# A change to a kernel

A Trainium2 kernel in raw Bass. Each change is traced through the code before it is run; then its result is given, and at the end why.

## The inputs

From the reference program:

~~~python
kernel_name = 'mk_flamingo_gated_d4_seqx_r8_b4f111'
~~~

The reference program's inputs, by name, type and shape:

~~~text
x: float32 [16, 128, 128]
ctx_1024: float32 [16, 128, 128]
mask_BxS2_bk0: bool [16, 128]
mask_Bx1xSxS2_ik1: int32 [16, 1, 128, 128]
mask_Bx1x1xS2_ik0: int32 [16, 1, 1, 128]
g_xattn: float32 [4]
g_ffn: float32 [4]
L0_xattn_ln_x_g: float32 [128]
L0_xattn_ln_x_b: float32 [128]
L0_xattn_ln_l_g: float32 [128]
L0_xattn_ln_l_b: float32 [128]
L0_xattn_q_gamma: float32 [64]
L0_xattn_k_gamma: float32 [64]
L0_xattn_W_q: float32 [128, 128]
L0_xattn_W_kv: float32 [128, 256]
L0_xattn_W_out: float32 [128, 128]
L0_xattn_b_out: float32 [128]
L0_ffn_gate_weight: float32 [16, 128]
L0_ffn_expert_up: float32 [16, 128, 64]
L0_ffn_expert_down: float32 [16, 64, 128]
L0_ffn_shared_up: float32 [128, 256]
L0_ffn_shared_down: float32 [256, 128]
L1_xattn_Wq: float32 [128, 1024]
L1_xattn_Wk: float32 [128, 1024]
L1_xattn_Wv: float32 [128, 1024]
L1_xattn_Wo: float32 [1024, 128]
L1_xattn_bo: float32 [128]
L1_ffn_W_fc: float32 [512, 128]
L1_ffn_b_fc: float32 [512]
L1_ffn_A_fc: float32 [16, 128]
L1_ffn_B_fc: float32 [512, 16]
L1_ffn_W_proj: float32 [128, 512]
L1_ffn_b_proj: float32 [128]
L1_ffn_A_proj: float32 [16, 512]
L1_ffn_B_proj: float32 [128, 16]
L2_xattn_Wq: float32 [128, 128]
L2_xattn_bq: float32 [128]
L2_xattn_Wk: float32 [128, 128]
L2_xattn_bk: float32 [128]
L2_xattn_Wv: float32 [128, 128]
L2_xattn_bv: float32 [128]
L2_xattn_Wo: float32 [128, 128]
L2_xattn_bo: float32 [128]
L2_ffn_gate_w: float32 [8, 128]
L2_ffn_expert_w: float32 [8, 128, 128]
L2_ffn_expert_b: float32 [8, 128]
L2_ffn_combine_w: float32 [128, 128]
L3_xattn_wq: float32 [128, 128]
L3_xattn_bq: float32 [128]
L3_xattn_wk: float32 [128, 128]
L3_xattn_bk: float32 [128]
L3_xattn_wv: float32 [128, 128]
L3_xattn_bv: float32 [128]
L3_xattn_wo: float32 [128, 128]
L3_xattn_bo: float32 [128]
L3_ffn_gate_weight: float32 [32, 128]
L3_ffn_e_score_correction_bias: float32 [32]
L3_ffn_experts_gate_up: float32 [32, 128, 128]
L3_ffn_experts_down: float32 [32, 128, 64]
L3_ffn_shared_gate_w: float32 [128, 128]
L3_ffn_shared_up_w: float32 [128, 128]
L3_ffn_shared_down_w: float32 [128, 128]
~~~

## The kernel

This version passes the check below. Parts that the changes do not touch are left out, as marked.

~~~python
import concourse.bass as bass
from concourse import mybir
from contextlib import ExitStack
F32 = mybir.dt.float32
BF16 = mybir.dt.bfloat16
I32 = mybir.dt.int32
U8 = mybir.dt.uint8
ALU = mybir.AluOpType
ACT = mybir.ActivationFunctionType
AX = mybir.AxisListType
P = 128
NB = 16
T = NB * P
GB = 4
NG = NB // GB
GT = GB * P
# ... lines 17 to 23 left out
C_EB = C_BFC + 4
# ... lines 25 to 31 left out
class Kernel:
    def __init__(self, nc, ctx, dram, out):
        self.nc, self.ctx, self.dram, self.out = nc, ctx, dram, out
        self.psum = ctx.enter_context(nc.psum_tensor("psum", [P, 8, 512], F32))
        self.bank = [self.psum[:, i, :] for i in range(8)]
        sb = self.sb
        self.x = sb("x", [P, T])
        self.xnt = sb("xnt", [P, T])
        self.ctx_tok = sb("ctx_tok", [P, T])
        self.ctxt = sb("ctxt", [P, T])
        self.big = [sb(f"big{i}", [P, T]) for i in range(3)]
        self.negb = sb("negb", [P, T])
        self.mask16 = self.negb[:, 0:T // 2].bitcast(BF16)
        self.ident = sb("ident", [P, P])
        self.headmask8 = sb("headmask8", [P, 16])
        self.headmask4 = sb("headmask4", [P, 4])
        self.ones8 = sb("ones8", [P, 4, 32])
        self.ident16 = sb("ident16", [P, P], BF16)
        self.gated_bo = sb("gated_bo", [P, 5, P])
        self.pick8 = sb("pick8", [P, 8])
        self.pick = sb("pick", [P, 8, P], BF16)
        self.mask3i = sb("mask3i", [P, 2 * P], I32)
        self.mask3f = sb("mask3f", [P, 2, 2 * P])
        self.mask3p = sb("mask3p", [P, 3, 2 * P], BF16)
        self.mask3 = sb("mask3", [P, 2 * P], BF16)
        self.cols = sb("cols", [P, NCOL])
        self.rows = sb("rows", [P, NROW])
        self.gate = sb("gate", [P, 8])
        self.minus_half = sb("minus_half", [P, NB])
        self.mv = sb("mv", [P, NB * 2])
        self.rstd = sb("rstd", [P, 5 * NB])
        self.mask0 = sb("mask0", [1, T], U8)
        self.floor = sb("floor", [P, 1])
        self.mask2 = sb("mask2", [P, T], I32)
        self.w = {}
        self.sels = sb("sels", [P, 2048], BF16)
        self.combt = sb("combt", [P, T], BF16)
        self.chosen = self.mask2[0:32, :].bitcast(F32)
        self.own = []
        self.work = sb("work", [P, 13 * 1024])
    def sb(self, name, shape, dt=F32):
        return self.ctx.enter_context(self.nc.sbuf_tensor(name, shape, dt))
    def sem(self, name):
        one = self.nc.alloc_semaphore(name)
        self.own.append(one)
        return one
    def stages(self, *makers):
# ... lines 79 to 84 stand in the diff
                in_turn([one.tensor(pe) for one in made])
            @block.scalar
            def _(act):
                in_turn([one.scalar(act) for one in made])
            @block.vector
            def _(dve):
                in_turn([one.vector(dve) for one in made])
            @block.gpsimd
            def _(pool):
                in_turn([one.gpsimd(pool) for one in made])
            @block.sync
            def _(sp):
                in_turn([one.sync(sp) for one in made])
        numbers = sorted(one.num for one in self.own)
        with self.nc.Block() as block:
            @block.gpsimd
            def _(pool):
                first = numbers[0]
                for n, after in zip(numbers, numbers[1:] + [None]):
                    if after != n + 1:
                        pool.sem_clear(range(first, n + 1))
                        first = after
# ... lines 107 to 110 left out
    def turned_masks(self):
        spare = self.mask2[:, :].bitcast(BF16)
        return self.mask16, self.negb[:, T // 2:].bitcast(BF16), spare[:, 0:T], spare[:, T:]
    def turn_full_mask(self, sp, set_up, turned):
        sp.wait_ge(set_up, 1)
        for g, to in enumerate(self.turned_masks()[1:], 1):
            at = 32 * g
            sp.dma_start(to[0:P - at, :], self.mask16[at:, :]).then_inc(turned, 16)
            sp.dma_start(to[P - at:, :], self.mask16[0:at, :]).then_inc(turned, 16)
    def full_mask_rows(self, b, g):
        mask = self.turned_masks()[g]
        for r in range(4):
            of, to = slice(32 * r, 32 * r + 32), (r + g) % 4
            yield slice(32 * to, 32 * to + 32), self.ident16[of, of], mask[of, b * P:(b + 1) * P]
# ... lines 125 to 141 left out
        dve.sem_inc(done, 1)
    def key_mask_rows(self, b, g):
        r = slice(32 * g, 32 * g + 32)
        yield slice(0, P), self.pick[r, b % 8, :], self.mask3[r, b // 8 * P:(b // 8 + 1) * P]
# ... lines 146 to 154 stand in the diff
            next(one)
        next(one)
        if n + 1 < len(programs):
            next(programs[n + 1])
        for _ in one:
            raise AssertionError("a program yields twice")
class Arena:
    def __init__(self, k, at=0):
        self.k, self.at = k, at
# ... lines 164 to 187 left out
def load_weights(k, sp, layers):
    for s in layers:
        for dst, src in weights_of_layer(k, s):
            sp.dma_start(dst, src).then_inc(k.late[s], 16)
def place_weights(k):
# ... lines 193 to 196 left out
    k.late = {s: k.sem(f"weights{s}_loaded") for s in range(4)}
    k.late_count = {s: 16 * len(list(weights_of_layer(k, s))) for s in range(4)}
    k.loaded = {n: k.sem(n + "_loaded") for n in ("x", "second_x", "ctx", "second_ctx", "first", "mask", "xt", "ctxt", "rows")}
def first_loads(k, sp):
# ... lines 201 to 207 left out
    sp.dma_start(k.ctx_tok[:, 0:half], d["ctx"][:, 0:half]).then_inc(k.loaded["ctx"], 16)
    sp.dma_start(k.ctx_tok[:, half:T], d["ctx"][:, half:T]).then_inc(k.loaded["second_ctx"], 16)
    sp.dma_start(k.xnt[:, :], d["xt"]).then_inc(k.loaded["xt"], 16)
# ... lines 211 to 213 left out
def constants(k, pool, made):
    pool.memset(k.ident[:, :], 0.0).then_inc(made, 1)
    pool.memset(k.headmask8[:, :], 1.0).then_inc(made, 1)
    pool.memset(k.ones8[:, :, :], 0.0).then_inc(made, 1)
    pool.memset(k.minus_half[:, :], -0.5)
    pool.wait_ge(made, 3)
    pool.affine_select(out=k.ident[:, :], in_=k.ident[:, :], compare_op=ALU.not_equal, fill=1.0,
                       base=0, pattern=[[-1, P]], channel_multiplier=1).then_inc(made, 1)
    m = k.headmask8[:, :]
    pool.affine_select(out=m, in_=m, compare_op=ALU.is_ge, fill=0.0, base=0, pattern=[[-8, 16]],
                       channel_multiplier=1).then_inc(made, 1)
    pool.wait_ge(made, 5)
    pool.affine_select(out=m, in_=m, compare_op=ALU.is_ge, fill=0.0, base=7, pattern=[[8, 16]],
                       channel_multiplier=-1).then_inc(made, 1)
# ... lines 228 to 230 left out
class NormalisedTail:
    def __init__(self, k, a, S, out, per):
        self.k, self.S, self.out, self.per = k, S, out, per
        self.xn = a.take(2 * P * per, "p (n c) -> p n c", n=2)
        self.mv = k.mv[:, :].rearrange("p (b two) -> p b two", two=2)
        self.var, self.r, self.t, self.nr, self.nm = (k.rstd[:, n * NB:(n + 1) * NB] for n in range(5))
        self.links = 0
    def link(self, pool, ins):
        self.links += 1
        ins.then_inc(self.S["chain"], 1)
        pool.wait_ge(self.S["chain"], self.links)
    def root(self, pool, n):
        S, of = self.S, slice(n * self.per, (n + 1) * self.per)
        var, r, t, nr, nm = (one[:, of] for one in (self.var, self.r, self.t, self.nr, self.nm))
        pool.wait_ge(S["stated"], 2 * (n + 1) * self.per)
# ... lines 246 to 252 left out
        pool.tensor_tensor(nm, self.mv[:, of, 0], nr, ALU.mult).then_inc(S["root"], 1)
    def scale(self, act, n):
        S = self.S
        act.wait_ge(S["root"], n + 1)
        if n >= 2:
            act.wait_ge(S["turned"], n - 1)
        for i in range(self.per):
            b = n * self.per + i
# ... lines 261 to 266 stand in the diff
        if n:
            pe.wait_ge(S["kept"], n)
        for i in range(self.per):
            mm = pe.transpose(self.out(n)[:, i * P:(i + 1) * P], self.xn[:, n % 2, i * P:(i + 1) * P],
                              self.k.ident[:, :])
        mm.then_inc(S["turned"], 1)
    def keep(self, act, n):
        S, w = self.S, self.per * P
        act.wait_ge(S["turned"], n + 1)
        act.activation(self.k.xnt[:, n * w:(n + 1) * w], self.out(n)[:, 0:w], ACT.Copy)\
           .then_inc(S["kept"], 1)
def latent_attention(k):
    nc, bank, psum = k.nc, k.bank, k.psum
# ... lines 280 to 286 left out
    var, std, root, t, far = (a.take(2 * NB) for _ in range(5))
# ... lines 288 to 296 left out
    wq, wkv, wo = (k.w[n] for n in ("wq0", "wkv0", "wo0"))
    mask = k.negb[0:1, :].bitcast(BF16)[:, 0:(NB + 1) * P].rearrange("p (b c) -> p b c", c=P)
    S = {n: k.sem("a0_" + n) for n in
         ("ident", "made", "mask", "gained", "centred", "set", "stats", "rooted", "gates", "fixed", "proj", "put", "sq",
# ... lines 301 to 307 stand in the diff
        return root_step(p) + (2 if p < 5 else 1)
    def slot(n):
        n %= 9
        return k.big[n // 3][:, n % 3 * 640:n % 3 * 640 + 640]
# ... lines 312 to 316 left out
    def tensor(pe):
        def weights():
            pe.wait_ge(S["gained"], 6)
            pe.wait_ge(S["made"], 1)
# ... lines 321 to 325 left out
        def project(n):
            of = slice(n * P, (n + 1) * P)
# ... lines 328 to 330 left out
            elif n >= 2:
                pe.wait_ge(S["put"], n - 1)
# ... lines 333 to 335 left out
            else:
                pe.wait_ge(S["put"], n)
# ... lines 338 to 347 left out
        def score(n):
            if n == 0:
                pe.wait_ge(S["mask"], 3)
                pe.wait_ge(S["made"], 4)
# ... lines 352 to 361 left out
        def turn_weights(n):
# ... lines 363 to 367 left out
            elif n == NB - 1:
# ... lines 369 to 372 left out
        def gather(n):
            pe.wait_ge(S["pt"], n + 1)
            if n:
                pe.wait_ge(S["added"], n)
# ... lines 377 to 381 left out
            mm.then_inc(S["pv"], 1)
        def out(n):
            pe.wait_ge(S["o"], n + 1)
            pe.wait_ge(S["put"], min(NB, n + 7))
            if n == 0:
                pe.wait_ge(S["fixed"], 1)
            for h in range(2):
                r, y = slice(64 * h, 64 * h + 64), (bank[2][:, 256:384], bank[7][:, P:2 * P])[h]
                mm = pe.matmul(y, ot[r, n % 2, :], wo[r, :], start=True, stop=True)
            mm.then_inc(S["out"], 1)
# ... lines 392 to 399 stand in the diff
                turn_weights(s - 6)
            if 0 <= s - 7 < NB:
# ... lines 402 to 407 stand in the diff
                gather(s - 6)
            for p in range(NB // 2 - 1):
# ... lines 410 to 415 stand in the diff
            act.wait_ge(k.loaded["first"], 48)
            act.wait_ge(S["ident"], 6)
            for at, w, gain in ((0, wkv[:, P:2 * P], "ln_l_g"), (P, wq[:, :], "ln_l_g"), (2 * P, wkv[:, 0:P], "ln_l_g"),
                                (3 * P, wkv[:, :], "ln_x_g")):
                act.activation(gained[:, at:at + w.shape[1]], w, ACT.Copy, scale=k.col(gain)).then_inc(S["gained"], 1)
            for n, name in enumerate(("ln_l_b", "ln_x_b")):
                act.activation(shifts[:, n, :], k.ident[:, :], ACT.Identity, scale=0.0, bias=k.col(name))\
# ... lines 423 to 429 left out
        def square(n):
            act.wait_ge(S["put"], n + 1)
# ... lines 432 to 434 left out
        def exponential(n):
# ... lines 436 to 439 left out
            for h in range(2):
                ins = act.activation(prob[:, n % 2, 256 * h:256 * h + 256], bank[4 + h][:, 0:256], ACT.Exp,
                                     scale=norm[:, 6 * n + h:6 * n + h + 1], bias=shift[:, n % 2, h:h + 1],
                                     accum_out=rsum[:, n % 2, h:h + 1])
            ins.then_inc(S["exp"], 1)
        def keep_weights(n):
            act.wait_ge(S["pturn"], n + 1)
            if n >= 2:
                act.wait_ge(S["pv"], n - 1)
            act.activation(probt[:, n % 2, :], bank[6][:, :], ACT.Copy).then_inc(S["pt"], 1)
        def keep_turned(n):
# ... lines 451 to 455 left out
            act.activation(qt[:, n % 2, :], bank[3][:, 0:P], ACT.Copy, scale=k.col("q_gamma"))
            act.activation(kt[:, n % 2, :], bank[3][:, P:3 * P], ACT.Copy).then_inc(S["tq"], 1)
        def keep_gathered(n):
            act.wait_ge(S["pv"], n + 1)
# ... lines 460 to 465 left out
        act.activation(mask[:, 0:NB, :].rearrange("p b c -> p (b c)"), k.mask0[:, :], ACT.Identity, scale=-MASKED,
                       bias=k.floor[0:1, :]).then_inc(S["mask"], 1)
# ... lines 468 to 470 left out
        act.activation(k.gate[:, :], k.rows[:, R_G:R_G + 8], ACT.Tanh).then_inc(S["gates"], 1)
        yield
        for s in range(STEPS):
# ... lines 474 to 481 stand in the diff
                keep_turned(s - 4)
            if 0 <= s - 5 < NB:
                exponential(s - 5)
            if 0 <= s - 6 < NB:
                keep_weights(s - 6)
                keep_gathered(s - 6)
# ... lines 488 to 494 stand in the diff
        def link(ins):
            stats[0] += 1
            ins.then_inc(S["stats"], 1)
            dve.wait_ge(S["stats"], stats[0])
        def masks():
            dve.wait_ge(S["ident"], 6)
            dve.tensor_scalar(centre, k.ident[:, :], 1.0 / P, None, ALU.subtract).then_inc(S["made"], 1)
            dve.tensor_reduce(k.headmask4[:, :], k.headmask8[:, :].rearrange("p (g i) -> p i g", g=4), AX.X,
                              ALU.add).then_inc(S["made"], 1)
            dve.tensor_reduce(k.pick8[:, :], k.ident[:, :].rearrange("p (m j) -> p j m", j=8), AX.X, ALU.add)\
               .then_inc(S["made"], 1)
            dve.wait_ge(S["made"], 3)
            dve.tensor_copy(k.pick[:, :, :], k.pick8[:, :].unsqueeze(2).broadcast_to([P, 8, P])).then_inc(S["made"], 1)
        def roots():
            for n in range(2 * NB):
                if n % 8 == 0:
                    dve.wait_ge(k.loaded[("x", "second_x", "ctx", "second_ctx")[n // 8]], 16)
                src, b = (k.x, k.ctx_tok)[n // NB], n % NB
                ins = dve.bn_stats(bn[:, n, :], src[:, b * P:(b + 1) * P])
            link(ins)
# ... lines 515 to 538 left out
        def put(n):
# ... lines 540 to 542 left out
            if n >= 9:
                dve.wait_ge(S["pv"], n - 8)
            dve.scalar_tensor_tensor(out=slot(n)[:, 0:384], in0=bank[n % 2][:, 0:384], scalar=root[:, n:n + 1],
                                     in1=own_b, op0=ALU.mult, op1=ALU.add)
            dve.scalar_tensor_tensor(out=slot(n)[:, 384:640], in0=bank[2][:, 0:256],
                                     scalar=root[:, NB + n:NB + n + 1], in1=other_b, op0=ALU.mult, op1=ALU.add)\
               .then_inc(S["put"], 1)
# ... lines 550 to 564 left out
        def residual_of(n):
# ... lines 566 to 573 left out
            dve.scalar_tensor_tensor(out=xb, in0=bank[7][:, P:2 * P], scalar=rinv[:, n % 2, 1:2], in1=xb, op0=ALU.mult,
                                     op1=ALU.add).then_inc(S["added"], 1)
            dve.wait_ge(S["added"], n + 1)
# ... lines 577 to 582 left out
        for s in range(STEPS):
# ... lines 584 to 588 left out
                residual_of(s - 7)
            if 0 <= s - 6 < NB:
                total(s - 6)
            if s < NB:
# ... lines 593 to 598 stand in the diff
        def link(ins):
            done[0] += 1
            ins.then_inc(S["rms"], 1)
            pool.wait_ge(S["rms"], done[0])
        def norms(p):
            of = slice(12 * p, 12 * p + 12)
# ... lines 605 to 615 left out
        def biased(g):
            xg = k.x[:, g * GT:(g + 1) * GT].rearrange("p (b c) -> p b c", b=GB)
# ... lines 618 to 640 left out
    def ready(eng, g):
        eng.wait_ge(S["kept"], 2 * g + 2)
    return Stage(tensor, scalar, vector, gpsimd, sync, ready)
def small_head_attention(k, prev, tag, sub, names, bias_q, bias_k, bv, bo, mask_rows, set_mask, weights_of, selectors,
                         turn_mask=None):
    nc, bank, psum = k.nc, k.bank, k.psum
# ... lines 647 to 661 left out
    scale = 8.0 ** -0.5
    S = {n: k.sem(f"{tag}_" + n) for n in
         (*(("rotated",) if turn_mask else ()), "setup", "stepped", "zero", "proj", "k", "q", "v", "km", "vp", "score", "max", "sub", "exp", "turn", "pt", "pv",
          "ones", "kept_pv", "token", "inv", "on", "back", "ot", "out", "added", "stated", "xb", "sel", "chain", "root", "normed", "turned", "kept")}
    after = NormalisedTail(k, a, S, lambda n: bank[4], 2)
# ... lines 667 to 678 left out
    def tensor(pe):
# ... lines 680 to 725 left out
        def gather(b):
# ... lines 727 to 737 left out
            mm.then_inc(S["pv"], 1)
# ... lines 739 to 756 left out
        def out(b):
            pe.wait_ge(S["ot"], b + 1)
            if b:
                pe.wait_ge(S["added"], b)
            pe.matmul(bank[7][:, 0:P], ot[:, b % 2, :], wo[:, :], start=True, stop=True)\
              .then_inc(S["out"], 1)
        pe.wait_ge(k.late[weights_of], k.late_count[weights_of])
# ... lines 764 to 808 left out
    def gpsimd(pool):
# ... lines 810 to 825 left out
        for b in range(NB + 1):
            if 0 < b < NB:
                keys(b)
            if b:
# ... lines 830 to 832 left out
                if m >= 2:
                    pool.wait_ge(S["pv"], m - 1)
# ... lines 835 to 850 left out
    def scalar(act):
        def evict(g, which, src):
            if which == 0:
                act.activation(kt[:, g % 2, :], src[:, :], ACT.Identity, bias=bias_k).then_inc(S["k"], 1)
# ... lines 855 to 867 left out
        def keep_gathered(b):
            act.wait_ge(S["pv"], b + 1)
# ... lines 870 to 904 left out
    def vector(dve):
        gate = k.gate[:, sub:sub + 1]
        def residual_of(b):
# ... lines 908 to 912 left out
            dve.scalar_tensor_tensor(out=xb, in0=bank[7][:, 0:P], scalar=gate, in1=xb, op0=ALU.mult,
                                     op1=ALU.add).then_inc(S["added"], 1)
            dve.wait_ge(S["added"], b + 1)
# ... lines 916 to 927 left out
        dve.wait_ge(k.late[weights_of], k.late_count[weights_of])
# ... lines 929 to 955 left out
    def ready(eng, g):
        eng.wait_ge(S["kept"], 2 * g + 2)
# ... lines 958 to 963 left out
def wide_attention(k, prev, tag, out_t, loads):
    nc, bank, psum, sub = k.nc, k.bank, k.psum, 2
# ... lines 966 to 977 left out
    S = {n: k.sem(f"{tag}_" + n) for n in
         ("xb", "fill", "fillv", "kq", "v", "score", "max", "sub", "exp", "sum", "inv", "norm", "turn",
          "pt", "pv", "ot", "out", "read", "stated", "chain", "root", "normed", "turned", "kept")}
    after = NormalisedTail(k, a, S, lambda n: bank[7], 1)
    U = 2 * NB
    def tokens(u):
# ... lines 984 to 990 left out
    def sync(sp):
        prev.over(sp)
        sp.wait_ge(k.late[2], k.late_count[2])
        for dst, src in loads:
            sp.dma_start(dst[:, :], src).then_inc(k.late[3], 16)
# ... lines 996 to 998 left out
    def tensor(pe):
# ... lines 1000 to 1036 left out
        def gather(u, half):
# ... lines 1038 to 1052 left out
            mm.then_inc(S["pv"], 1)
# ... lines 1054 to 1068 left out
        for u in range(U + 2):
            ahead = u + 1 < U
# ... lines 1071 to 1143 left out
    def scalar(act):
        def evict(u, n, src):
# ... lines 1146 to 1149 left out
            else:
                act.activation(qt[:, u % 2, at], src[:, :], ACT.Copy, scale=0.125).then_inc(S["kq"], 1)
# ... lines 1152 to 1158 left out
        def keep_gathered(u, half):
            act.wait_ge(S["pv"], 2 * u + half + 1)
# ... lines 1161 to 1165 left out
        for u in range(U + 1):
            ahead, behind = u + 1 < U, u >= 1
# ... lines 1168 to 1250 left out
    def ready(eng, g):
        eng.wait_ge(S["kept"], GB * (g + 1))
# ... lines 1253 to 1261 left out
class Route:
    NONE, MARK = -3e38, 3e38
    def __init__(self, k, a, tag, E, groups, top_groups, top, kind, gate_w, rbias=None, factor=1.0, spread=False, at=6):
        self.turns = [(0, False), (0, True), (1, True), (2, True), (3, False)] if spread else \
            [(g, False) for g in range(NG)]
        self.spread, self.at = spread, at
        self.k, self.E, self.G, self.top_groups, self.top = k, E, groups, top_groups, top
        self.kind, self.gate_w, self.rbias, self.factor = kind, gate_w, rbias, factor
        def take(n, words=NB):
            return a.take(words * n, "p (t e) -> p t e", t=words)
        self.st = a.take(GT)
        self.s, self.w, self.low = take(E), take(E), take(E)
        self.base = take(E) if rbias is not None else self.s
        self.v = take(E + 8 - top)
        self.rep = take(E + 8 - top)
        if groups:
            spare = 8 - top_groups if groups >= 8 else 0
            self.gsc, self.grep = take(groups + spare), take(groups + spare)
            self.gmask = take(groups)
            self.tmp = [take(groups) for _ in range(4)]
        self.tot, self.best = a.take(NB), take(8)
        self.parts = a.take((3 * NB * E + 1) // 2).bitcast(BF16).rearrange("p (t q e) -> p t q e", t=NB, q=3)
        self.S = {n: k.sem(f"{tag}_" + n) for n in
                  ("logit", "st", "turn", "chain", "shift", "exp", "parts", "turn2", "comb", "stored")}
    def logits(self, pe, prev, groups):
        k, S = self.k, self.S
# ... lines 1288 to 1293 left out
        k, S = self.k, self.S
# ... lines 1295 to 1299 left out
        k, S, rows = self.k, self.S, 3 * self.E
# ... lines 1301 to 1313 left out
        k, S = self.k, self.S
# ... lines 1315 to 1321 left out
        k, S, rows = self.k, self.S, 3 * self.E
# ... lines 1323 to 1330 left out
    def choose(self, dve):
        k, S, E, G, best = self.k, self.S, self.E, self.G, self.best
# ... lines 1333 to 1335 left out
        def link(ins):
            done[0] += 1
            ins.then_inc(S["chain"], 1)
# ... lines 1339 to 1341 left out
        def mark(marked, val, n, count):
            for b in range(NB):
                ins = dve.max(best[:, b, :], val[:, b, 0:n])
# ... lines 1345 to 1347 left out
            for b in range(NB):
                ins = dve.match_replace(marked[:, b, :], best[:, b, :], val[:, b, :], self.MARK)
            link(ins)
        def ranked(val, out, count, cmp, rank):
            for e in range(G):
                ins = dve.memset(rank[:, :, e:e + 1], float(G - 1 - e))
# ... lines 1354 to 1365 left out
        for c in range(GB):
            ins = dve.tensor_copy(s[:, c::GB, :], k.bank[5][:, c * P:(c + 1) * P]
# ... lines 1368 to 1380 left out
        else:
# ... lines 1382 to 1401 left out
            for b in range(0, NB, 4):
                ins = dve.tensor_tensor(v[:, b:b + 4, 0:E].rearrange("p t (g s) -> p t g s", s=gs),
                                        q[:, b:b + 4], self.gmask[:, b:b + 4, :].unsqueeze(3)
                                        .broadcast_to([P, 4, G, gs]), ALU.mult)
            link(ins)
# ... lines 1407 to 1412 left out
            link(dve.tensor_scalar(tot, tot, self.factor, None, ALU.mult))
            link(dve.tensor_tensor(w, w, wide(tot, E), ALU.mult))
        link(dve.tensor_copy(parts[:, :, 0, :], w))
        link(dve.tensor_tensor(low, w, parts[:, :, 0, :], ALU.subtract))
# ... lines 1417 to 1423 stand in the diff
    LAG = 4 if one_down else 2
    ROOT, NORM, TURN = lags
    routed = routing is not None
    second = tiles[0][2] is not None
# ... lines 1428 to 1430 left out
    H = J if one_down else 3
    h3 = a.take(H * GT, "p (n c) -> p n c", n=H) if routed else None
    by_dma, WR = routed and r.spread, 4
    spread = a.take(WR * GT, "p (n c) -> p n c", n=WR) if by_dma else None
    landed = [k.sem(f"{tag}_weights{n}") for n in range(WR)] if by_dma else None
    sent = [n for n in range(8, N - J) if n % J < J - 1] if by_dma else []
    selected = [n for n in range(N) if tiles[n % J][3] is not None and n not in sent]
    u = a.take(2 * GT, "p (n c) -> p n c", n=2) if second else None
    if not last_sub:
        tail = Arena(k, TAIL_AT)
        xn = tail.take(2 * GT, "p (n c) -> p n c", n=2)
        bn, mv = tail.take(6 * GB, "p (b c) -> p b c", b=GB), tail.take(2 * NB, "p (b c) -> p b c", b=NB)
        var, rstd, t, minus, shift = (tail.take(NB) for _ in range(5))
    q = requantise(k, a, bank[3]) if requantise else None
    R = ahead + 3
# ... lines 1446 to 1452 stand in the diff
    names += ["biased"] if bias is not None else []
    names += ["stored"] if last_sub else ["stated", "aggr", "chain", "rstd", "normed", "turned", "kept"]
    S = {n: k.sem(f"{tag}_" + n) for n in names}
    weighted = [t[3] is not None for t in tiles]
    W = sum(weighted)
    def made(n):
        return n // J * W + sum(weighted[:n % J + 1])
    weighted_tiles = [n for n in range(N) if weighted[n % J]]
    up_banks = (bank[0], bank[1], bank[3]) if one_down else (bank[0], bank[1])
    B = len(up_banks)
    head = head or B
    y = (bank[6], bank[6] if second else bank[2])
# ... lines 1465 to 1471 stand in the diff
                eng.wait_ge(S["made"], made(n - R))
            else:
                eng.wait_ge(S["down"], n - R + 1)
    def last(g):
        return (g + 1) * J - 1 + LAG
    def tail_at(m, late):
        for g in range(NG):
            if m == (last(NG - 2) + late + g if joint and late and g < NG - 1 else last(g) + late):
# ... lines 1480 to 1500 stand in the diff
                c = selected.index(n)
                pe.wait_ge(r.S["comb"], r.turns.index((g, False)) + 1)
                if c >= 2:
                    pe.wait_ge(S["made"], made(selected[c - 2]))
                pe.matmul(bank[4 + c % 2][:, :], tiles[j][3], k.combt[:, g * GT:(g + 1) * GT],
                          start=True, stop=True).then_inc(S["sel"], 1)
        def down(n):
            g, j = divmod(n, J)
            if one_down:
# ... lines 1510 to 1512 left out
                if j == 1 and g >= 2:
                    pe.wait_ge(S["added"], g - 1)
                for b in range(GB):
                    mm = pe.matmul(y[g % 2][:, b * P:(b + 1) * P], h3[:, (n - 1) % H, b * P:(b + 1) * P], tiles[j][4],
                                   start=j == 1 and b == 0, stop=j == J - 1, skip_group_check=True)
                mm.then_inc(S["down"], 1)
                return
            if weighted[j]:
                pe.wait_ge(S["made"], made(n))
                h = h3[:, (made(n) - 1) % H, :]
            else:
                wait_ready(pe, n)
                h = ring[n % R]
            if j == 0 and g >= (1 if second else 2):
                pe.wait_ge(S["added"], g if second else g - 1)
            for b in range(GB):
                mm = pe.matmul(y[g % 2][:, b * P:(b + 1) * P], h[:, b * P:(b + 1) * P], tiles[j][4],
                               start=j == 0 and b == 0, stop=j == J - 1,
                               skip_group_check=True)
            mm.then_inc(S["down"], 1)
        def turn(g):
            pe.wait_ge(S["normed"], g + 1)
            if g:
                pe.wait_ge(S["kept"], g)
            for b in range(GB):
                mm = pe.transpose(turned[:, b * P:(b + 1) * P], xn[:, g % 2, b * P:(b + 1) * P],
                                  k.ident[:, :])
            mm.then_inc(S["turned"], 1)
        if routed:
# ... lines 1542 to 1563 stand in the diff
                r.turn_back(pe, m)
            if 0 <= m - LAG < N:
                down(m - LAG)
            if m == N - 1 + LAG:
                yield
            if not last_sub and (g := tail_at(m, TURN)) is not None:
                turn(g)
            if q is not None:
                q.tensor(pe, m)
    def scalar(act):
        def activate(n):
            j = n % J
            act.wait_ge(S["up"], n + 1)
            wait_free(act, n)
            act.activation(ring[n % R], up_banks[n % B][:, :], function,
                           bias=tiles[j][1] if tiles[j][1] is not None else 0.0).then_inc(S["act"], 1)
            if second:
                act.wait_ge(S["up2"], n + 1)
                if n >= 2:
                    act.wait_ge(S["prod"], n - 1)
                act.activation(u[:, n % 2, :], bank[2 + n % 2][:, :], ACT.Copy).then_inc(S["second"], 1)
        def scale_group(g):
            act.wait_ge(S["rstd"], g + 1)
            if g >= 2:
                act.wait_ge(S["turned"], g - 1)
            for b in range(GB):
                at = g * GB + b
# ... lines 1591 to 1597 stand in the diff
            r.scores(act)
        for n in range(head, ahead):
# ... lines 1600 to 1605 stand in the diff
            if m + ahead < N:
                activate(m + ahead)
            if routed and 1 <= m < len(r.turns):
                r.keep(act, m)
            if m == N - 1 + LAG:
                yield
            if on_act and (g := tail_at(m, NORM)) is not None:
                scale_group(g)
            if not last_sub and (g := tail_at(m, TURN)) is not None:
                act.wait_ge(S["turned"], g + 1)
                act.activation(k.xnt[:, g * GT:(g + 1) * GT], turned[:, :], ACT.Copy).then_inc(S["kept"], 1)
    def vector(dve):
        gate = k.gate[:, sub:sub + 1]
        def weigh(n):
            c = made(n) - 1
# ... lines 1621 to 1629 left out
            if c >= H:
                if one_down:
                    dve.wait_ge(S["down"], (n - H) // 2 + 1)
                else:
                    dve.wait_ge(S["down"], weighted_tiles[c - H] + 1)
            dve.tensor_tensor(h3[:, c % H, :], weights, ring[n % R], ALU.mult).then_inc(S["made"], 1)
        def add(g):
            xg = k.x[:, g * GT:(g + 1) * GT]
            dve.wait_ge(S["down"], (g + 1) * (J // 2 if one_down else J))
            if bias is not None:
                dve.wait_ge(S["biased"], g + 1)
            dve.scalar_tensor_tensor(out=xg, in0=y[g % 2][:, :], scalar=gate, in1=xg, op0=ALU.mult,
                                     op1=ALU.add).then_inc(S["added"], 1)
        def statistics(g):
            dve.wait_ge(S["added"], g + 1)
            for b in range(GB):
                ins = dve.bn_stats(bn[:, b, :], k.x[:, (g * GB + b) * P:(g * GB + b + 1) * P])
            ins.then_inc(S["stated"], 1)
            dve.wait_ge(S["stated"], g + 1)
            for b in range(GB):
                ins = dve.bn_aggr(mv[:, g * GB + b, :], bn[:, b, :])
            ins.then_inc(S["aggr"], 1)
        def normalise_group(g):
            dve.wait_ge(S["rstd"], g + 1)
            if g >= 2:
                dve.wait_ge(S["turned"], g - 1)
            for b in range(GB):
                dst = xn[:, g % 2, b * P:(b + 1) * P]
                ins = dve.tensor_scalar(dst, k.x[:, (g * GB + b) * P:(g * GB + b + 1) * P],
                                        mv[:, g * GB + b, 0:1], rstd[:, g * GB + b:g * GB + b + 1],
                                        ALU.subtract, ALU.mult)
            ins.then_inc(S["normed"], 1)
# ... lines 1662 to 1676 left out
    def gpsimd(pool):
        def multiply(n):
            pool.wait_ge(S["second"], n + 1)
            pool.tensor_tensor(ring[n % R], ring[n % R], u[:, n % 2, :], ALU.mult).then_inc(S["prod"], 1)
        def sum_pair(n):
            one, other = h3[:, (n - 1) % H, :], h3[:, n % H, :]
            pool.wait_ge(S["made"], n + 1)
            pool.tensor_tensor(one, one, other, ALU.add).then_inc(S["summed"], 1)
        def reciprocal_root(n):
# ... lines 1686 to 1688 left out
            def link(ins):
                done[0] += 1
                ins.then_inc(S["chain"], 1)
# ... lines 1692 to 1725 left out
    def sync(sp):
        def store(g):
            sp.wait_ge(S["added"], g + 1)
            sp.dma_start(k.out[:, g * GT:(g + 1) * GT], k.x[:, g * GT:(g + 1) * GT]).then_inc(S["stored"], 16)
# ... lines 1730 to 1733 left out
        def spread_weights(n):
            g, j = divmod(n, J)
            s = sent.index(n)
            if s >= WR:
                sp.wait_ge(S["made"], made(sent[s - WR]))
            for half in range(2):
                sp.dma_start(spread[64 * half:64 * half + 64, s % WR, :],
                             k.dram["chosen"][2 * j + half:2 * j + half + 1, g * GT:(g + 1) * GT]
                             .broadcast_to([64, GT])).then_inc(landed[s % WR], 16)
        yield
        yield
        if last_sub:
# ... lines 1746 to 1748 left out
            for n in sent:
                if n >= J and n % J == 8:
                    store(n // J - 1)
# ... lines 1752 to 1754 left out
            sp.wait_ge(S["stored"], 16 * NG)
    def ready(eng, g):
        eng.wait_ge(S["kept"], g + 1)
    def all_added(eng):
# ... lines 1759 to 1765 stand in the diff
        self.peak, self.allpeak, self.per_step, self.step_size, self.spread = (a.take(2) for _ in range(5))
        self.ones, self.turned_max = a.take(P), a.take(2)[0:2, 0:1]
        self.q = a.take(512)
        self.chain, self.peaked, self.reduced, self.lora = (
            k.sem("l1w_" + n) for n in ("chain", "peak", "reduced", "lora"))
        self.weights = (k.w["wfc"], k.w["wproj"])
        self.done = 0
    def link(self, dve, ins):
        self.done += 1
        ins.then_inc(self.chain, 1)
        dve.wait_ge(self.chain, self.done)
    def vector(self, dve, m):
        k, bank, q, step_size, per_step = self.k, self.bank, self.q, self.step_size, self.per_step
        if m == 4:
            dve.wait_ge(k.late[1], k.late_count[1])
# ... lines 1781 to 1784 left out
        elif m == 7:
# ... lines 1786 to 1812 left out
    def tensor(self, pe, m):
        k, bank = self.k, self.bank
# ... lines 1815 to 1824 left out
        elif m == 19:
# ... lines 1826 to 1830 left out
def build(nc, dram, out):
    ctx = ExitStack()
    with ctx:
# ... lines 1834 to 1841 left out
        up2 = [(cut("ew2", j), k.cols[:, C_EB + j:C_EB + j + 1], None, k.sels[:, j * P:(j + 1) * P],
                w["comb2"][:, :]) for j in range(8)]
        up3 = [(cut("g3", j), None, cut("u3", j), k.sels[:, j * P:(j + 1) * P], cut("down3", j)) for j in range(16)]
        up3 += [(w["sg3"][:, :], None, w["su3"][:, :], None, w["sd3"][:, :])]
# ... lines 1846 to 1852 stand in the diff
            return wide_attention(k, prev, "ab1", k.big[0], g3u3)
        def f1(prev):
            return feed_forward(k, prev, "f1", 3, up1, ACT.Gelu, ahead=2, lags=(1, 3, 4), on_act=True,
                                bias=k.gated_bo[:, 3, :])
        def a2(prev):
            return small_head_attention(k, prev, "a2", 4, ("wq2", "wk2", "wv2", "wo2"), k.col("bq2"), k.col("bk2"),
                                        k.rows[:, R_BV2:R_BV2 + P], k.gated_bo[:, 0, :], k.full_mask_rows,
                                        k.set_full_mask, 2, (8, 128), k.turn_full_mask)
        def f2(prev):
            return feed_forward(k, prev, "f2", 5, up2, ACT.Silu, ahead=12, lags=(4, 7, 8), on_act=True, one_down=True,
                                spare=(k.big[0], k.big[2], k.negb),
                                routing=dict(E=8, groups=None, top_groups=None, top=2, kind="softmax",
                                             gate_w=w["gate2"]))
        def a3(prev):
            return small_head_attention(k, prev, "a3", 6, ("wq3", "wk3", "wv3", "wo3"), k.col("bq3"), k.col("bk3"),
                                        k.rows[:, R_BV3:R_BV3 + P], k.gated_bo[:, 1, :], k.key_mask_rows,
                                        k.set_key_mask, 3, (32, 64))
        def f3(prev):
            return feed_forward(k, prev, "f3", 7, up3, ACT.Silu, ahead=16, lags=(0, 0, 0),
                                spare=(k.big[0], k.big[2], k.negb, k.ctxt),
                                routing=dict(E=32, groups=8, top_groups=4, top=6, kind="sigmoid", gate_w=w["gate3"],
                                             rbias=k.rows[:, R_SB:R_SB + 32], factor=2.5, spread=True))
        def a0(prev):
# ... lines 1876 to 1878 left out
def layout(i):
# ... lines 1880 to 1883 left out
    def tiles(x):
# ... lines 1885 to 1934 left out
def kernel(**inputs):
# ... lines 1936 to 1940 left out
    dram = {n[3:]: nc.dram_tensor(n, v.shape, mybir.dt.from_np(v.dtype), kind="ExternalInput").ap()
            for n, v in arrays.items()}
    dram["chosen"] = nc.dram_tensor("chosen", (32, T), F32, kind="Internal").ap()
# ... lines 1944 to 1948 left out
~~~

## The check

Each version is built for the chip and then run in the instruction-level simulator with its race detector on. The run must end, and the outputs must be finite and agree with the reference within bounds. A version can fail by a data race, a semaphore race, a deadlock, NaN or inf, wrong values, a read of memory that it has not written, or a refusal by the build. The simulator fills memory that was never written with NaN and refuses most reads of bytes that still belong to an earlier tile. The race detector takes semaphore waits and drains, with what follows from them, as order. Queue order serves between TensorE's matmuls and transposes, except in the row-tile case below; on another engine it does not order a compute instruction's write after an earlier compute instruction's read, whatever the distance. It also counts as data races, when nothing orders them, two engines on one PSUM bank and 32-partition quadrant, reads included; two matmuls from different row tiles of one tiling mode into one bank and quadrant; and two Pool instructions in which different Q7 cores both read or both write the same 16 partitions, the cores being counted from each operand's start partition. A wait on an engine's compute instruction covers its earlier compute instructions. Most reads of SBUF or PSUM bytes last written under another tensor's name are refused, padding included.

## Change 1, to the kernel above

~~~diff
--- before.py
+++ after.py
@@ -79,6 +79,7 @@
         self.own, made = [], []
         for make in makers:
             made.append(make(made[-1] if made else None))
+        self.made = made
         with self.nc.Block() as block:
             @block.tensor
             def _(pe):
@@ -146,9 +147,10 @@
     def col(self, name):
         return self.cols[:, COL[name]:COL[name] + 1]
 class Stage:
-    def __init__(self, tensor, scalar, vector, gpsimd, sync, ready, added=None, over=None):
+    def __init__(self, tensor, scalar, vector, gpsimd, sync, ready, added=None, over=None, early_up=None, put_by=None):
         self.tensor, self.scalar, self.vector, self.gpsimd, self.sync = tensor, scalar, vector, gpsimd, sync
         self.ready, self.added, self.over = ready, added, over
+        self.early_up, self.put_by = early_up, put_by
 def in_turn(programs):
     for n, one in enumerate(programs):
         if n == 0:
@@ -261,6 +263,16 @@
             ins = act.activation(self.xn[:, n % 2, i * P:(i + 1) * P], self.k.x[:, b * P:(b + 1) * P], ACT.Identity,
                                  scale=self.r[:, b:b + 1], bias=self.nm[:, b:b + 1])
         ins.then_inc(S["normed"], 1)
+    def scale_last(self, dve, n):
+        S = self.S
+        dve.wait_ge(S["root"], n + 1)
+        dve.wait_ge(S["turned"], n - 1)
+        dve.wait_ge(S["normed"], n)
+        for i in range(self.per):
+            b = n * self.per + i
+            ins = dve.tensor_scalar(self.xn[:, n % 2, i * P:(i + 1) * P], self.k.x[:, b * P:(b + 1) * P],
+                                    self.r[:, b:b + 1], self.nm[:, b:b + 1], ALU.mult, ALU.add)
+        ins.then_inc(S["normed"], 1)
     def turn(self, pe, n):
         S = self.S
         pe.wait_ge(S["normed"], n + 1)
@@ -301,7 +313,8 @@
           "sum", "rms", "key", "turn", "tq", "score", "max", "shift", "exp", "inv", "pturn", "pt", "pv", "o", "out",
           "half", "added", "stated", "xb", "sel", "chain", "root", "normed", "turned", "kept")}
     after = NormalisedTail(k, a, S, lambda n: bank[6] if n < 6 else bank[4], 2)
-    STEPS, LAST = NB + 7, NB + 5
+    STEPS = NB + 7
+    EARLY = {16: (0,), 17: (1,), 18: (2,), 19: (3,), 20: (4,), 21: (5, 6), 22: (7,)}
     def root_step(p):
         return 2 * p + (9 if p < 6 else 8)
     def turn_step(p):
@@ -392,8 +405,6 @@
         weights()
         yield
         for s in range(STEPS):
-            if s == LAST:
-                yield
             if 0 <= s - 4 < NB:
                 turn(s - 4)
             if 0 <= s - 6 < NB:
@@ -402,6 +413,10 @@
                 out(s - 7)
             if s < NB:
                 project(s)
+            for n in EARLY.get(s, ()):
+                if n == 0:
+                    pe.wait_ge(S["put"], NB)
+                k.made[1].early_up(pe, n)
             if 0 <= s - 4 < NB:
                 score(s - 4)
             if 0 <= s - 6 < NB:
@@ -410,6 +425,7 @@
                 if s == turn_step(p):
                     pe.wait_ge(S["pt"], min(NB, s - 5))
                     after.turn(pe, p)
+        yield
         after.turn(pe, NB // 2 - 1)
     def scalar(act):
         def weights():
@@ -474,8 +490,6 @@
             for p in range(NB // 2 - 1):
                 if s == turn_step(p) + 1:
                     after.keep(act, p)
-            if s == LAST:
-                yield
             if 0 <= s - 1 < NB:
                 square(s - 1)
             if 0 <= s - 4 < NB:
@@ -488,7 +502,7 @@
             for p in range(NB // 2 - 1):
                 if s == root_step(p) + 1:
                     after.scale(act, p)
-        after.scale(act, NB // 2 - 1)
+        yield
         after.keep(act, NB // 2 - 1)
     def vector(dve):
         stats = [0]
@@ -593,6 +607,11 @@
                 put(s)
             if s == 0:
                 gated()
+            for n in EARLY.get(s, ()):
+                if n == 4:
+                    dve.wait_ge(S["pv"], 12)
+                k.made[1].put_by(dve, n)
+        after.scale_last(dve, NB // 2 - 1)
         yield
     def gpsimd(pool):
         done = [0]
@@ -1417,7 +1436,7 @@
         link(dve.tensor_copy(parts[:, :, 1, :], low))
         dve.tensor_tensor(parts[:, :, 2, :], low, parts[:, :, 1, :], ALU.subtract).then_inc(S["parts"], 1)
 def feed_forward(k, prev, tag, sub, tiles, function, ahead, lags, one_down=False, routing=None, spare=(), bias=None,
-                 requantise=None, joint=False, on_act=False, head=None):
+                 requantise=None, joint=False, on_act=False, head=None, early=0):
     nc, bank = k.nc, k.bank
     J = len(tiles)
     N = NG * J
@@ -1446,7 +1465,7 @@
     ring = [one[:, n * GT:(n + 1) * GT] for one in spare for n in range(NG)][:R]
     ring += [a.take(GT) for _ in range(R - len(ring))]
     assert last_sub or a.at <= TAIL_AT, a.at
-    names = ["up", "act", "down", "added"]
+    names = ["up", "raw", "early", "act", "down", "added"]
     names += ["up2", "second", "prod"] if second else []
     names += ["sel", "made"] if routed else []
     names += ["summed"] if one_down else []
@@ -1465,7 +1484,10 @@
     turned = bank[7]
     DOWNS = NG * (J // 2 if one_down else J)
     def wait_ready(eng, n):
-        eng.wait_ge(S["prod"] if second else S["act"], n + 1)
+        if n < early:
+            eng.wait_ge(S["early"], n + 1)
+        else:
+            eng.wait_ge(S["prod"] if second else S["act"], n - early + 1)
     def wait_free(eng, n):
         if n >= R:
             if weighted[(n - R) % J]:
@@ -1480,21 +1502,26 @@
                 return g
         return None
     roots = [(0, NG - 1), (NG - 1, NG)] if joint else [(g, g + 1) for g in range(NG)]
+    def up(pe, n):
+        g, j = divmod(n, J)
+        tokens = slice(g * GT, (g + 1) * GT)
+        if prev and j == 0:
+            prev.ready(pe, g)
+        if B <= n < B + early:
+            pe.wait_ge(S["raw"], n - B + 1)
+        elif n >= B:
+            pe.wait_ge(S["act"], n - B - early + 1)
+        pe.matmul(up_banks[n % B][:, :], tiles[j][0], k.xnt[:, tokens], start=True, stop=True)\
+          .then_inc(S["up"], 1)
+        if second:
+            if n >= 2:
+                pe.wait_ge(S["second"], n - 1)
+            pe.matmul(bank[2 + n % 2][:, :], tiles[j][2], k.xnt[:, tokens], start=True, stop=True)\
+              .then_inc(S["up2"], 1)
+    def put_by(dve, n):
+        dve.wait_ge(S["up"], n + 1)
+        dve.tensor_copy(ring[n], up_banks[n % B][:, :]).then_inc(S["raw"], 1)
     def tensor(pe):
-        def up(n):
-            g, j = divmod(n, J)
-            tokens = slice(g * GT, (g + 1) * GT)
-            if prev and j == 0:
-                prev.ready(pe, g)
-            if n >= B:
-                pe.wait_ge(S["act"], n - B + 1)
-            pe.matmul(up_banks[n % B][:, :], tiles[j][0], k.xnt[:, tokens], start=True, stop=True)\
-              .then_inc(S["up"], 1)
-            if second:
-                if n >= 2:
-                    pe.wait_ge(S["second"], n - 1)
-                pe.matmul(bank[2 + n % 2][:, :], tiles[j][2], k.xnt[:, tokens], start=True, stop=True)\
-                  .then_inc(S["up2"], 1)
         def select(n):
             g, j = divmod(n, J)
             if n in selected:
@@ -1542,22 +1569,22 @@
             pe.wait_ge(k.late[{1: 0, 5: 2, 7: 3}[sub]], k.late_count[{1: 0, 5: 2, 7: 3}[sub]])
             if head == B:
                 r.logits(pe, prev, range(NG - 1))
-        for n in range(head):
-            up(n)
+        for n in range(early, head):
+            up(pe, n)
         if routed and head > B:
             r.logits(pe, prev, range(NG - 1))
         yield
         if routed:
             r.logits(pe, prev, range(NG - 1, NG))
         for n in range(head, ahead):
-            up(n)
+            up(pe, n)
             if routed and n == head:
                 r.turn(pe)
         if routed:
             r.turn_back(pe, 0)
         for m in range(N + LAG + TURN + 1):
             if m + ahead < N:
-                up(m + ahead)
+                up(pe, m + ahead)
             if m < N:
                 select(m)
             if routed and 1 <= m < len(r.turns):
@@ -1591,7 +1618,7 @@
                 ins = act.activation(xn[:, g % 2, b * P:(b + 1) * P], k.x[:, at * P:(at + 1) * P], ACT.Identity,
                                      scale=rstd[:, at:at + 1], bias=shift[:, at:at + 1])
             ins.then_inc(S["normed"], 1)
-        for n in range(head):
+        for n in range(early, head):
             activate(n)
         yield
         if routed:
@@ -1600,6 +1627,11 @@
             if n == 4 and one_down:
                 r.exponential(act)
             activate(n)
+        for n in range(early):
+            j = n % J
+            act.wait_ge(S["raw"], n + 1)
+            act.activation(ring[n], ring[n], function, bias=tiles[j][1] if tiles[j][1] is not None else 0.0)\
+               .then_inc(S["early"], 1)
         if routed:
             r.keep(act, 0)
         for m in range(N + LAG + TURN + 1):
@@ -1759,7 +1791,7 @@
         eng.wait_ge(S["added"], NG)
     def over(eng):
         eng.wait_ge(S["down"], DOWNS)
-    return Stage(tensor, scalar, vector, gpsimd, sync, ready, all_added, over)
+    return Stage(tensor, scalar, vector, gpsimd, sync, ready, all_added, over, up, put_by)
 class Requantise:
     def __init__(self, k, a, bank):
         self.k, self.bank = k, bank
@@ -1846,7 +1878,7 @@
         g3u3 = [(w["g3"], dram["g3"]), (w["u3"], dram["u3"])]
         def f0(prev):
             return feed_forward(k, prev, "f0", 1, up0, ACT.Silu, ahead=24, lags=(1, 3, 4), requantise=Requantise,
-                                head=6, spare=(k.ctx_tok, *k.big, k.negb),
+                                head=13, early=8, spare=(k.ctx_tok, *k.big, k.negb),
                                 routing=dict(E=16, groups=4, top_groups=2, top=4, kind="sigmoid", gate_w=w["gate0"],
                                              factor=2.5, at=3))
         def ab1(prev):
~~~

### Trace

1. Inventory in diff order.
- `stages` stores `self.made`; `Stage` gains `early_up` and `put_by`.
- `scale_last` is new: a DVE version of `scale`, touching `xn`, `root`, `turned`, `normed`.
- `latent_attention`: `LAST` and its yields go. `EARLY` gives tiles 0..7 at steps 16..22. PE calls `early_up`, DVE calls `put_by` and then `scale_last`; the second yields move behind the loops.
- `feed_forward`: semaphores `raw` and `early`, new counts in `wait_ready` and `up`, `up` lifted out of `tensor`, head loops start at `early`, and an in-place ACT loop over `ring[0..7]`.
- `f0`: `head=13, early=8`.

2. Yields. `in_turn` takes two yields from a program, then starts the next one, then finishes. PE and ACT of the latent stage each lose the yield at `LAST` and gain one before the last `turn`/`keep`. DVE keeps its last yield, with `scale_last` in front. The counts hold. `k.made[1]` is read while the block is traced, after `made` is filled. The maker list is left out; slot 1 is taken as f0.

3. Banks. f0 has `one_down=False`, so B=2 on banks 0 and 1. `put(n)` reads `bank[n % 2]` up to n=15. Early `up(0)` at step 16 follows `pe.wait_ge(S["put"], NB)`, so both banks have been read. The visible later latent users are banks 2, 3, 4, 5, 6 and 7. Then `up(2)` waits raw 1, `up(7)` raw 6, `up(8)` raw 7, `up(9)` raw 8. `up(10)` waits act 10-2-8+1=1, which is `activate(8)`, the last reader of bank 0. `up(12)` waits act 3, `activate(10)`. Each wait names exactly the bank's previous reader.

4. Is `second` true in f0? `up0` is left out. `Requantise` is given bank 3, which a second projection would occupy, so it is taken as false. `wait_ready` for n=8 then wants act 1, and for n=7 early 8; both match the increments.

5. Inputs of the early matmul. J is left out, but 16 experts give at least 16 tiles, so n=0..12 all read group 0. `prev.ready(pe, 0)` at n=0 wants kept 2. `keep(1)` comes at ACT step 14, since root_step(1)=11 and turn_step(1)=13. PE at step 16 can receive that.

6. Destination bytes. The ring takes spares in order: 0..3 in `ctx_tok`, 4..7 in `big[0]`, 8..11 in `big[1]`, 12 in `big[2]`. The visible use of `ctx_tok` is `bn_stats`, closed by `link(ins)` on DVE. `big[0]` holds slots 0, 1, 2, last used by n=9, 10, 11. `put_by(4)` follows `dve.wait_ge(S["pv"], 12)`, so gather 11 is complete, and the turn and score of those blocks precede it on PE. Is ACT's `square(11)` ordered? Its result leads through the norm to exp, `pturn`, `pt` and `pv`, so it is. `activate(8..12)` writes `big[1]` and `big[2]` after up 9 or more. Those matmuls are issued after gather 15, and PE matmuls complete in program order, so the slots are free.

7. Progress of PE, DVE and ACT.
- Step 16: `up(0)` needs put 16, from DVE step 15.
- Step 20: `up(4)` needs raw 3, from DVE step 18.
- Step 21: `up(5)`, `up(6)` need raw 4 and 5, from DVE steps 19 and 20. DVE step 20 wants only `out(13)` (PE step 20), `up(4)` and pv 12.
- Step 22: `up(7)` needs raw 6; DVE step 21 gives it after `out(14)` and up 6, both before it on PE.
- PE `turn(6)` at 21 wants normed 7, from ACT `scale(6)` at step 21. That leads through Pool to DVE step 20. ACT's own step 21 wants pturn 16 and pv 16, both earlier on PE.
No cycle appears.

8. `scale_last(7)`. It waits root 8, turned 6 and normed 7. The buffer is `xn[:, 1]`, last read by `turn(5)`, and turned 6 covers it. The ACT write by `scale(5)` is covered by normed 7, which also keeps the eighth increment behind the first seven. `k.x` blocks 14 and 15 were written by DVE with an `added` wait. `mult` by `r` then `add` of `nm` equals the ACT form `r*x + nm`. `tensor_scalar` with two same-dtype [P, 1] fp32 scalars is legal by the Trainium skill's VectorE page.

9. PE finishes with `turn(7)`: normed 8, kept 7. `keep(6)` is at ACT step 22, turn_step(6)=21 plus 1. ACT then runs `activate(8..12)` and `keep(7)`. PE's `up(8..12)` needs raw 8 and those activations, so the order is consistent.

10. In-place early activations. They wait raw n+1, read and write `ring[n]` on ACT, and increment `early`. They come before the main loop. `down` of a weighted tile waits `made`; `weigh`'s opening lines are left out. The next writer of `ring[0]` is `activate(27)`, behind `wait_free` on `made(0)`, since R=27. Banks 0 and 1 are not used by this loop.

11. Weights. The f0 wait `pe.wait_ge(k.late[...])` stands in `tensor`, which now runs after early tiles 0..7. What orders the DMA of `tiles[j][0]` before `up(0)`? No printed line in the latent stage waits on `k.late[0]`. The printed `loaded["first"]` count of 48 is three DMAs, and ACT then uses `wq`, `wkv` and the columns, so `wo0` seems to be loaded under another semaphore. PE takes `wo` in `out(0)` behind `pe.wait_ge(S["fixed"], 1)`, at step 7, before step 16. If `wo0` belongs to layer 0's late weights, the producer of `fixed` has waited late[0] and the order follows. `weights_of_layer` and that producer are left out; this place stays open and is not counted as a shown fault.

12. Semaphores. Each of the four feed-forward stages gains two. Printed names: a0 38, a2 and a3 67, wide 24, routes 30, late and loaded 13, feed-forward stages 53 with `landed`, requantise 4, in total 229. With eight more this is 237. SBUF does not grow.

13. Weighing. Banks, slots, counts and progress all close. The riskiest new access is the read of f0's expert weights by `up(0)` at step 16; the line that most likely closes it is `pe.wait_ge(S["fixed"], 1)`, by what follows from it. If it does not, a data race would come first. The forecast is a pass with moderate confidence.

Verdict before the run: it passes the check (chance of passing: 60 in 100).

### Result

The version failed with a data race.

~~~text
RaceCondition: Single-core race (core 0)
READ(w_up0) without proper synchronization with prior op WRITE(w_up0) that updates weights0_loaded to 32, but this READ only waited on weights0_loaded >= 0. The prior op is SDMA packets on HWDGE queue of SP (qSPDynamicHW) engines 0,1,2,3,4,5,6,7,8,9,10,11,12,13,14,15 (#13 on engine 0).
Prior Instruction I-7834 :  SP DMACopy out=[dt.float32@w_up0_set:[[1024, 128], [1, 1024]]] in=[dt.float32@in_up0_set:[[1024, 128], [1, 1024]]] queue=qSPDynamicHW mode=Copy oob_is_err=True cce_op=AluOpType.bypass single_packet=False ant_dge_precooked=True  update:S[weights0_loaded]+=16
Current Instruction I-454 :  PE Matmult wait:S[a0_kept]>=2 out=[dt.float32@psum_set:[[4096, 128], [1, 512]]] in=[dt.float32@xnt_set:[[2048, 128], [1, 512]], dt.float32@w_up0_set:[[1024, 128], [1, 128]]] start_tensor_calc=True stop_tensor_calc=True tile_size=(128, 128) tile_position=(0, 0)  update:S[f0_up]++1
~~~

## Trying a fix

Step 11 raised this place and left it open. The message settles it: `w_up0`, counted at `weights0_loaded` 32, is read by `up(0)` (I-454) with at least 0 awaited. The repair needs the full layer count on PE before `EARLY` tile 0; later early tiles follow in queue order.

~~~diff
--- before.py
+++ after.py
@@ -417,4 +417,5 @@
                 if n == 0:
                     pe.wait_ge(S["put"], NB)
+                    pe.wait_ge(k.late[0], k.late_count[0])
                 k.made[1].early_up(pe, n)
             if 0 <= s - 4 < NB:
~~~

The wait names the same semaphore and full count that `tensor` of f0 already uses for its weights, so all early matmuls follow the loads. If the left-out SP lines held those loads behind a late event of the latent stage, PE would deadlock; the low packet number #13 makes that unlikely. A further fault hidden by this one, in the left-out lines of `weigh` or `residual_of`, is the larger risk. A pass is the likelier outcome. Chance of passing: 77 in 100.

The patched version passed the check.

The run confirms that the wait closes the race and that no deadlock follows; the patched version was not run on a chip. The patch cures the fault, and the early tiles stay at steps 16 to 22 of the latent stage. The forecast argued from "the low packet number #13" to SP lines that are left out, so that was a guess.

## Why change 1 failed

By the Trainium skill's page "DMA: Bandwidth & Descriptors", only the full completion count says that the data has landed. Before the change, every `up` of f0 followed the late wait at the head of `tensor` in `feed_forward` on PE; the change left that wait behind. A chip is exposed too. Whether the copy would in practice land before step 16 was not tried.

The trace in hindsight. Step 11 noted that no printed latent line waits on `k.late[0]`. It then leaned on `pe.wait_ge(S["fixed"], 1)`, supposing that `wo0` belongs to layer 0's late weights and that the unseen producer of `fixed` had waited for them. Step 13 called this the line that "most likely closes it", and the failing run refutes that. The diff shows the printed PE wait left behind in `tensor` while the reads move ahead of it. With no replacement printed, that deserved more weight than the supposed chain.

Step 5 also reasons badly: "16 experts give at least 16 tiles". `up3` has 16 expert tiles for `E=32`, and `w_up0` is 1024 wide, eight slices of 128. J is likely 8 or slightly more, so some of `up(8)` to `up(12)` may reach group 1, where `prev.ready` waits again. Tiles 0 to 7 likely stay in group 0.

Step 7 says that DVE step 20 "wants only" `out(13)`, `up(4)` and `pv` 12. The printed `total(s - 6)` also runs at that step, and its body is left out, so the word "only" is not shown.

To carry over. When a change issues a stage's instructions from an earlier stage, list the waits at the head of the function they left and find for each one what now orders the first hoisted read, such as the same wait on the reading engine, or a chain of waits that leads to it through another engine. A chain that is only supposed proves nothing, so a load wait without a printed replacement should weigh against a forecast of passing.
